# A change to a kernel

A Trainium2 kernel in raw Bass. Each change is traced through the code before it is run; then its result is given, and at the end why.

## The inputs

The reference program's inputs, by name, type and shape:

~~~text
x: float32 [128, 32, 512]
cond_512: float32 [128, 64]
L0_cond_weights: float32 [4, 32, 32, 3]
L0_cond_biases: float32 [4, 32]
L0_cond_mod_w: float32 [4, 32, 64]
L0_cond_mod_b: float32 [4, 32]
L0_ffn_w_gate_up: float32 [2752, 512]
L0_ffn_w_down: float32 [512, 1376]
L1_cond_weights: float32 [4, 32, 32, 3]
L1_cond_biases: float32 [4, 32]
L1_cond_mod_w: float32 [4, 32, 64]
L1_cond_mod_b: float32 [4, 32]
L1_ffn_up: float32 [16, 32, 128]
L1_ffn_down: float32 [16, 128, 32]
L1_ffn_perm: int32 [512]
~~~

## The kernel

This version passes the check below. Parts that the changes do not touch are left out, as marked.

~~~python
from contextlib import ExitStack
import numpy as np
import concourse.bass as bass
from concourse import mybir
F32 = mybir.dt.float32
F32R = mybir.dt.float32r
I32 = mybir.dt.int32
ALU = mybir.AluOpType
ACT = mybir.ActivationFunctionType
BATCH, CH, LEN = 128, 32, 512
P = 128
J = 4
NBLK = LEN // J
STYLE = 64
KT = 3
# ... lines 16 to 19 left out
TB = 16
TOK = TB * CH
TURNS = BATCH // TB
GB = 4
GROUPS = BATCH // GB
SUBS = TB // GB
HB = TB // 2
HN = HB * CH
INNER = NBLK - 2
TQ, TL, TU = 5, 7, 9
WINDOWS = 3 * J
FF = 1376
FCH = [(c, min(P, FF - c)) for c in range(0, FF, P)]
NF = len(FCH)
HEADS, HM = 16, 128
HPQ = P // CH
SEG = 3
# ... lines 37 to 39 left out
def compose_coefficients():
    kb = np.convolve(np.array(BLUR), np.array(BLUR)) * 2.0
# ... lines 42 to 49 left out
class Sems:
    def __init__(self, ctx, nc, L):
        def sem(name):
            return ctx.enter_context(nc.semaphore(f"{name}_{L}"))
# ... lines 54 to 62 left out
        self.piece_in = [sem(f"piece_in{i}") for i in range(4)]
# ... lines 64 to 66 left out
        self.rows_in = sem("rows_in")
        self.a4_in = sem("a4_in")
        self.res_in = [sem(f"res_in{s}") for s in range(SUBS)]
        self.out_done = [sem(f"out_done{s}") for s in range(SUBS)]
        self.e_in = [sem(f"e_in{hh}") for hh in range(2)]
        self.conv_ready = sem("conv_ready")
# ... lines 73 to 75 left out
        self.lifted = sem("lifted")
        self.kept = sem("kept")
        self.first_ready = sem("first_ready")
        self.act_done = sem("act_done")
# ... lines 80 to 85 stand in the diff
            self.hid_ready = sem("hid_ready")
            self.down_done = sem("down_done")
            self.ends_kept = sem("ends_kept")
        else:
            self.gathers = sem("gathers")
            self.onehot = sem("onehot")
            self.perm_ready = sem("perm_ready")
            self.t_high = sem("t_high")
            self.t_ready = sem("t_ready")
# ... lines 95 to 101 stand in the diff
STEP_LIFT = 36
STEP_STYLED = 47
class NetSteps:
    def __init__(self, g0, groups, vec_before, net_before):
# ... lines 106 to 109 left out
        self.before = vec_before
# ... lines 111 to 124 left out
def build(nc, d, out):
    x1_dram = nc.dram_tensor("x1_scratch", [BATCH, CH, J, NBLK], F32, kind="Internal").ap()
    x_of = [d["x0"], x1_dram]
    y_of = [x1_dram, out]
    a4_dram = [nc.dram_tensor(f"a4_rows_{L}", [BATCH, CH], F32, kind="Internal").ap() for L in range(2)]
    edge_dram = [nc.dram_tensor(f"edge_rows_{L}", [2 * SEG, J, GROUPS, GB, CH], F32, kind="Internal").ap()
                 for L in range(2)]
    MM = nc.tensor.matmul
    V = nc.vector
    with ExitStack() as top:
        def sb(name, shape, dt=F32, c=top):
            return c.enter_context(nc.sbuf_tensor(name, shape, dt))
        bank = [top.enter_context(nc.psum_tensor(f"bank{i}", [P, 512], F32)) for i in range(8)]
# ... lines 138 to 143 stand in the diff
        tg = sb("tg", [P, NTAB, GROUPS])
        bt = sb("bt", [P, 3, GROUPS])
        modb = sb("modb", [P, LAYERS])
        bias = sb("bias", [P, LAYERS])
# ... lines 148 to 158 left out
        with ExitStack() as place:
            before_rows = sb("before_rows", [P, SUBS * 512], F32, place)
        rows = sb("rows", [2 * SEG, SUBS, 512], F32R)
        pick = sb("pick", [2 * SEG, P], F32R)
        with ExitStack() as place:
            sb("before_e", [P, (2 * J + 1) * TOK - 2 * SEG * P], F32, place)
            mid_e = sb("mid_e", [P, 2 * SEG * P], F32R, place)
        taps_e = sb("taps_e", [P, WINDOWS, TOK])
        xin = sb("xin", [P, TB, NBLK])
        a4 = sb("a4", [KT * CH, TOK])
# ... lines 169 to 175 left out
        middle = taps_e[:, J - 1:2 * J + 1, :].rearrange("p w n -> p (w n)")
        fb = middle[:, 0:2048]
        pick_raw = a4[0:2 * SEG, 0:P]
# ... lines 179 to 196 left out
        def load_styles(sp, L):
            S = sems[L]
            for dst, src in ((cond, d["cond"]), (modw, d["modw"][L]), (wio, d["wio"][L]),
                             (modb[:], d["modb"][L])):
                sp.dma_start(dst, src).then_inc(S.style_in, 16)
        def load_lifts(sp, L):
            S = sems[L]
            for dst, src in ((w2r[:], d["w2r"][L]), (coef[:], d["coef"]), (w4[:], d["w4"][L]),
                             (bias[:], d["bias"][L]), (ident[:], d["ident"]), (lift1[:], d["lift1"][L]),
                             (lift3a[:], d["lift3a"][L]), (lift3b, d["lift3b"][L])):
                sp.dma_start(dst, src).then_inc(S.lift_in, 16)
        N_STYLE, N_LIFT = 4, 8
        def load_a4(q, L, t):
            q.dma_start(a4[:], a4_dram[L].rearrange("b o -> (b o)")[bass.ds(t * TOK, TOK)]
                        .partition_broadcast(KT * CH)).then_inc(sems[L].a4_in, 16)
        def spread(sp, L, hh):
            for g in range(J):
                tiles = 3 if g == 0 else 2
                for j in range(J):
                    sp.dma_start(taps_e[CH * j:CH * (j + 1), g + j:g + j + J * (tiles - 1) + 1:J,
                                        hh * HN:(hh + 1) * HN],
                                 h3[CH * g:CH * (g + 1), 0:tiles, :]).then_inc(sems[L].e_in[hh], 16)
        def style_products(pe, L, b):
            pe.wait_ge(sems[L].style_in, 16 * N_STYLE)
            for l in range(LAYERS):
                last = MM(b[:, l * BATCH:(l + 1) * BATCH], modw[:, l, :], cond, start=True, stop=True)
            last.then_inc(sems[L].prods, 1)
        def style_sums(pe, L, b):
            pe.wait_ge(sems[L].vec, STEP_SQ)
            for l in range(LAYERS):
                last = MM(b[:, l * BATCH:(l + 1) * BATCH], wsq[:, l, :, :].rearrange("p r o -> p (r o)"),
                          sq[:, l, :], start=True, stop=True)
            last.then_inc(sems[L].prods, 1)
# ... lines 230 to 291 left out
        def step(pe, L, t, n, banks):
# ... lines 293 to 295 left out
            if n > 0:
                pe.wait_ge(S.kept, STEPS * t + n)
            if st == 0:
                pe.wait_ge(S.seed, 4 * t + 2 * (hh + 1))
                MM(a[:, 0:HN], lift1[:, 0:P], r0, start=True, stop=True)
                last = MM(a[0:CH, HN:2 * HN], lift1[:, P:P + CH], r0, start=True, stop=True)
            if st == 1:
                la, lb = (x.rearrange("p a b -> p (a b)") for x in (lift2a[:], lift2b))
                for c0, m, at in ((0, P, 0), (P, 3 * CH, HN)):
                    MM(a[0:m, at:at + HN], la[:, c0:c0 + m], h1a[:], start=True, stop=False)
                    last = MM(a[0:m, at:at + HN], lb[:, c0:c0 + m], h1b, start=False, stop=True)
            if st == 2:
# ... lines 308 to 310 left out
                last = MM(b[0:CH, 0:HN], lift3a[:, 2 * P:2 * P + CH], h2a[:], start=True, stop=True)
            last.then_inc(S.lifted, 1)
# ... lines 313 to 320 left out
        def keep(dve, L, t, n, banks):
# ... lines 322 to 324 left out
            dve.wait_ge(S.lifted, STEPS * t + n + 1)
# ... lines 326 to 330 left out
            for dst, src, at, m in tiles:
                f = tab[0:m, (A2, A1, A0)[st], bass.ds(t * TB + hh * HB, HB)].unsqueeze(2).to_broadcast([m, HB, CH])
                last = V.tensor_tensor(dst.rearrange("p (b o) -> p b o", b=HB),
                                       src[0:m, at:at + HN].rearrange("p (b o) -> p b o", b=HB), f, ALU.mult)
            last.then_inc(S.kept, 1)
            if n == 0:
                first_matrix(dve, L, t, 1)
        def net_tiles(steps, one, two, ta, bd, e, banks, net_in):
            G = steps.groups
# ... lines 340 to 348 left out
        def net_products(pe, L, T, stage):
            S = sems[L]
            bd, at = T["bd"], T["steps"]
            G = at.groups
            banks = T["banks"][stage]
            def taps(dst, l, ks, moving):
                for n, (k, src) in enumerate(zip(ks, moving)):
                    last = MM(dst, bd[:, l * KT + k, :], src, start=(n == 0), stop=(n == len(ks) - 1))
                last.then_inc(S.net, 1)
# ... lines 358 to 361 left out
            if stage == 1:
                pe.wait_ge(S.net_in, T["net_in"])
# ... lines 364 to 375 left out
            if stage == 4:
                pe.wait_ge(S.vec, at.vb)
                dst = banks[0][:, 0:SEG * G * J].rearrange("p (s g j) -> p g s j", s=SEG, j=J)
                taps(dst, 3, range(KT), [T["nvb"][:, :, :, k:k + 7:2] for k in range(KT)])
            if stage == 5:
                pe.wait_ge(S.vec, at.o)
                for s in range(SEG):
                    last = nc.tensor.transpose(banks[0][0:G * J, s * P:(s + 1) * P],
                                               T["ta"][:, s * G * J:(s + 1) * G * J], ident[:])
                last.then_inc(S.net, 1)
        def net_values(dve, L, T, link, stage):
            S = sems[L]
            at = T["steps"]
            G = at.groups
            own = slice(at.g0, at.g0 + G)
            banks = T["banks"].get(stage)
            def evacuate(b, dst, g0, gn, n, fa_, fb_):
                src = b[:, 0:gn * SEG * n].rearrange("p (g s n) -> p g s n", g=gn, s=SEG)
# ... lines 394 to 407 left out
            if stage == 0:
# ... lines 409 to 411 left out
                else:
                    dve.wait_ge(sems[0].ends_kept, at.g0 + G)
# ... lines 414 to 425 left out
            if stage == 2:
                for c, (g0, gn) in enumerate(at.one_chunks):
# ... lines 428 to 430 left out
                    evacuate(banks[2 * c + 1], ny[:, g0:g0 + gn, :, 1:17:2], g0, gn, 8, A2, 1)
# ... lines 432 to 438 left out
            if stage == 3:
                for c, (g0, gn) in enumerate(at.v_chunks):
                    dve.wait_ge(S.net, at.p3 + c + 1)
                    evacuate(banks[c], nv[:, g0:g0 + gn, :, :], g0, gn, NV, A3, 2)
# ... lines 443 to 447 left out
            if stage == 4:
                dve.wait_ge(S.net, at.p4 + 1)
                src = banks[0][:, 0:SEG * G * J].rearrange("p (s g j) -> p s g j", s=SEG, j=J)
                d3 = tg[:, D3, own].unsqueeze(1).unsqueeze(3).to_broadcast([P, SEG, G, J])
                link(V.tensor_tensor(no, src, d3, ALU.mult))
                link(V.tensor_scalar(no, no, bias[:, 3:4], None, ALU.add))
                link.at(at.o)
            if stage == 5:
                dve.wait_ge(S.net, at.p5 + 1)
                src = banks[0][0:G * J, 0:SEG * P].rearrange("p (s n) -> p s n", s=SEG)
                link(V.tensor_copy(T["e"][:, 0], src))
                link(V.tensor_tensor(T["e"][:, 1], src, T["e"][:, 0].bitcast(F32), ALU.subtract))
                link.at(at.edge)
        def net_left(pe, L, T, stage):
            at = T["steps"]
            pe.wait_ge(sems[L].vec, (at.x, at.one, at.y, at.v, at.o, at.edge)[stage])
        def store_edges(sp, L, T, stored):
            at = T["steps"]
            sp.wait_ge(sems[L].vec, at.edge)
            G = at.groups
            for j in range(J):
                sp.dma_start(edge_dram[L][:, j, at.g0:at.g0 + G, :, :].rearrange("r g b o -> g r (b o)"),
                             T["e"][j * G:(j + 1) * G].rearrange("p r s n -> p (r s) n").bitcast(F32)
                             ).then_inc(sems[L].edge_out, 16)
            sp.wait_ge(sems[L].edge_out, 16 * J * stored)
        def load_x(sp, L, t):
            for j in range(J):
                sp.dma_start(xin[CH * j:CH * (j + 1), :, :],
                             x_of[L][bass.ds(t * TB, TB), :, j, :].rearrange("b c n -> c b n")
                             ).then_inc(sems[L].x_in, 16)
        def load_rows(sp, L, t):
            for j in range(J):
                sp.dma_start(rows[:].bitcast(F32).rearrange("r g (b j o) -> r (g b) j o", b=GB, j=J)[:, :, j, :],
                             edge_dram[L][:, j, bass.ds(t * SUBS, SUBS), :, :].rearrange("r g b o -> r (g b) o")
                             ).then_inc(sems[L].rows_in, 16)
        def load_res(sp, L, t, s, res):
            NR = res.shape[1]
            x_rows = x_of[L].rearrange("b c j n -> (b c) (j n)")
            sp.dma_start(res[:, s % NR, :], x_rows[bass.ds(t * TOK + s * P, P), :]).then_inc(sems[L].res_in[s % NR], 16)
        def store_out(sp, L, t, s, res):
            NR = res.shape[1]
            y_rows = y_of[L].rearrange("b c j n -> (b c) (j n)")
            sp.wait_ge(sems[L].out_ready, SUBS * t + s + 1 + OUT0)
            sp.dma_start(y_rows[bass.ds(t * TOK + s * P, P), :], res[:, s % NR, :]).then_inc(sems[L].out_done[s % NR], 16)
        def reload_res(sp, L, t, s, res):
            NR = res.shape[1]
            if L == 0:
                sp.wait_ge(sems[L].ends_kept, SUBS * t + s + 1)
            sp.wait_ge(sems[L].out_done[s % NR], 16 * (SUBS // NR * t + s // NR + 1))
            load_res(sp, L, *((t, s + NR) if s + NR < SUBS else (t + 1, s + NR - SUBS)), res)
        def sync_turn(sp, L, t, res, edges=None):
            S = sems[L]
            NR = res.shape[1]
            sp.wait_ge(S.conv_ready, SUBS * t + SUBS)
            load_x(sp, L, t + 1)
            load_rows(sp, L, t + 1)
            for hh in range(2):
                sp.wait_ge(S.kept, STEPS * t + STEPS + 3 * (hh + 1))
                spread(sp, L, hh)
            if edges is not None:
                store_edges(sp, L, edges, 2)
# ... lines 509 to 530 stand in the diff
            return MM(dst, w_lo, m_hi, start=False, stop=final)
        def z_view(z, g):
            return z[:, :, P * g:P * (g + 1)].rearrange("p j (b o) -> p b j o", b=GB)
        def z_bank(g):
            return bank[g][:, :].rearrange("p (b j o) -> p b j o", b=GB, j=J)
        def z_high_parts(act, L, t, z_hi):
            for g in range(SUBS):
                act.wait_ge(sems[L].conv_ready, SUBS * t + g + 1)
                nc.scalar.activation(z_view(z_hi, g), z_bank(g), ACT.Copy).then_inc(sems[L].z_high, 1)
        def z_low_parts(dve, L, t, z_hi, z_lo):
            for g in range(SUBS):
# ... lines 542 to 556 stand in the diff
            dn_lo = sb("dn_lo", [P, NF, LEN], F32R, ctx)
            hid = sb("hid", [P, 2, TOK], F32, ctx)
            res = sb("res0", [P, 2, TOK], F32, ctx)
            with ExitStack() as pre:
                wide = GROUPS * SEG
                two, ta, bd = (sb(f"net_{n}_0", [P, w], F32, pre)[:] for n, w in
                               (("two", wide * NZ), ("ta", wide * NZ), ("bd", LAYERS * KT * P)))
                e = sb("net_e_0", [P, 2 * SEG * P], F32R, pre)[:]
# ... lines 565 to 575 stand in the diff
            pieces += [(d["dn"][i0:i0 + m, :], dn_hi[0:m, i, :], dn_lo[0:m, i, :])
                       for i, (i0, m) in enumerate(FCH)]
            def pair(c):
                return bank[2 * (c % 2)], bank[2 * (c % 2) + 1]
            BRIDGE = {1: {1: ("style", 0)}, 2: {1: ("style", 1)}, 3: {1: ("style", 2)}, 4: {1: ("net", 1)},
# ... lines 581 to 583 left out
            NT = (GROUPS // 2) * SEG
# ... lines 585 to 592 left out
            with nc.Block() as block:
                @block.sync
                def _(sp):
                    load_styles(sp, 0)
                    sp.dma_start(pick_raw, d["pick"]).then_inc(pick_in, 16)
                    load_lifts(sp, 0)
                    sp.dma_start(xe1[:], d["xe0"]).then_inc(S.net_in, 16)
                    sp.dma_start(T["bd"], d["bd"][0]).then_inc(S.net_in, 16)
# ... lines 601 to 607 left out
                    sp.wait_ge(zeroed, 2)
                    for hh in range(2):
                        sp.wait_ge(S.kept, 3 * (hh + 1))
                        spread(sp, 0, hh)
                    store_edges(sp, 0, T, 1)
                    load_rows(sp, 0, 0)
                    sp.wait_ge(S.piece_lo, len(pieces))
                    for s in range(2):
                        load_res(sp, 0, 0, s, res)
                    with sp.Fori(0, TURNS - 1) as t:
                        sync_turn(sp, 0, t, res)
                    t = TURNS - 1
                    sp.wait_ge(S.conv_ready, SUBS * TURNS)
                    load_styles(sp, 1)
                    load_lifts(sp, 1)
                    sp.dma_start(T1["bd"], d["bd"][1]).then_inc(N.net_in, 16)
                    sp.wait_ge(N.vec, STEP_A4)
                    sp.dma_start(a4_dram[1], a4t[:]).then_inc(N.a4_out, 16)
                    sp.wait_ge(N.a4_out, 16)
                    load_a4(sp, 1, 0)
                    load_x(sp, 1, 0)
                    store_edges(sp, 1, T1, 1)
# ... lines 630 to 657 stand in the diff
                        i0, m = FCH[c]
                        if c >= 2:
                            pe.wait_ge(S.mul_done, NF * t + c - 1)
                        for which, ready in ((0, S.first_ready), (1, S.second_ready)):
                            if which == 1 and between is not None:
                                between()
                            col = which * FF + i0
                            dst = pair(c)[which][0:m, :]
                            for j in range(J):
                                last = three(dst, gu_hi[:, j, col:col + m], gu_lo[:, j, col:col + m],
                                             z_hi[:, j, :], z_lo[:, j, :], j == 0, j == J - 1)
                            last.then_inc(ready, 1)
                    def down(t, c):
                        i0, m = FCH[c]
                        pe.wait_ge(S.hid_ready, NF * t + c + 1)
                        for s in range(SUBS):
                            hi = hid_hi[0:m, c % 2, P * s:P * (s + 1)]
                            lo = hid_lo[0:m, c % 2, P * s:P * (s + 1)]
                            last = three(bank[4 + s][:, :], hi, lo, dn_hi[0:m, c, :], dn_lo[0:m, c, :],
                                         c == 0, c == NF - 1)
                            if c == NF - 1:
                                last.then_inc(S.acc_ready, 1)
                        if c < NF - 1:
                            last.then_inc(S.down_done, 1)
                    def bridge(t, c, place):
                        kind, n = BRIDGE.get(c, {}).get(place, (None, 0))
                        if kind is not None:
                            pe.wait_ge(S.mul_done, NF * t + c)
# ... lines 686 to 691 left out
                    def bridge_left(c):
                        for kind, n in BRIDGE.get(c, {}).values():
                            if kind == "style":
                                pe.wait_ge(N.vec, (STEP_SQ, STEP_SUMS, STEP_A4)[n])
                            if kind == "net":
                                net_left(pe, 1, T1, n)
# ... lines 698 to 704 stand in the diff
                        pe.wait_ge(S.z_ready, SUBS * t + SUBS)
                        for c in range(NF):
                            if more and 2 <= c <= STEPS:
                                pe.wait_ge(S.kept, STEPS * t + STEPS + c)
                            if not more:
# ... lines 710 to 714 left out
                            if c >= 1:
                                pe.wait_ge(S.mul_done, NF * t + c)
                            if more and 1 <= c < STEPS:
                                step(pe, 0, t + 1, c, other)
                            if not more:
                                bridge(t, c, 1)
                            if c == 1 and more:
                                pe.wait_ge(S.kept, STEPS * t + STEPS + 1)
# ... lines 723 to 728 stand in the diff
                    first = (bank[4], bank[5])
                    step(pe, 0, 0, 0, first)
                    step(pe, 0, 0, 1, first)
                    net_products(pe, 0, T, 1)
                    step(pe, 0, 0, 2, first)
                    step(pe, 0, 0, 3, first)
                    net_products(pe, 0, T, 2)
                    step(pe, 0, 0, 4, first)
                    step(pe, 0, 0, 5, first)
# ... lines 738 to 744 stand in the diff
                        turn(t, True)
                    turn(TURNS - 1, False)
                @block.scalar
# ... lines 748 to 754 stand in the diff
                    nc.scalar.activation(pick[:], pick_raw, ACT.Copy).then_inc(pick_ready, 1)
# ... lines 756 to 766 stand in the diff
                            load_a4(act, 0, t + 1)
                        z_high_parts(act, 0, t, z_hi)
                        for c in range(NF):
                            m = FCH[c][1]
                            act.wait_ge(S.first_ready, NF * t + c + 1)
                            if c >= 2:
                                act.wait_ge(S.hid_ready, NF * t + c - 1)
                            nc.scalar.activation(hid[0:m, c % 2, :], pair(c)[0][0:m, :], ACT.Silu).then_inc(S.act_done, 1)
                            if not more and c == 2:
                                style_root(act, 1)
# ... lines 777 to 782 stand in the diff
                    style_factors_1(dve, 0, link, bank[0])
                    style_factors_2(dve, 0, link, bank[1])
                    style_factors_3(dve, 0, link, bank[2])
                    first = (bank[4], bank[5])
                    dve.engine_nop().then_inc(S.out_ready, OUT0)
# ... lines 788 to 790 left out
                    net_values(dve, 0, T, link, 0)
                    keep(dve, 0, 0, 1, first)
                    net_values(dve, 0, T, link, 1)
# ... lines 794 to 796 left out
                    net_values(dve, 0, T, link, 2)
                    keep(dve, 0, 0, 5, first)
                    for n in range(3, 6):
                        net_values(dve, 0, T, link, n)
                    next_link = Link(dve, N.vec)
                    def bridge(c, place):
                        kind, n = BRIDGE.get(c, {}).get(place, (None, 0))
# ... lines 804 to 815 left out
                    def hidden(t, c, m):
                        k = c % 2
                        if c >= 2:
                            dve.wait_ge(S.down_done, (NF - 1) * t + c - 1)
                        V.tensor_copy(hid_hi[0:m, k, :], hid[0:m, k, :]).then_inc(S.high_done, 1)
                        dve.wait_ge(S.high_done, NF * t + c + 1)
                        V.tensor_tensor(hid_lo[0:m, k, :], hid[0:m, k, :], hid_hi[0:m, k, :].bitcast(F32),
                                        ALU.subtract).then_inc(S.hid_ready, 1)
                    def turn(t, more):
                        if more:
                            first_matrix(dve, 0, t + 1, 0)
                        z_low_parts(dve, 0, t, z_hi, z_lo)
                        if more:
                            keep(dve, 0, t + 1, 0, (bank[4], bank[5]))
                        for c in range(NF):
                            m = FCH[c][1]
                            if not more:
                                bridge(c, 0)
                            dve.wait_ge(S.act_done, NF * t + c + 1)
                            dve.wait_ge(S.second_ready, NF * t + c + 1)
                            V.tensor_tensor(hid[0:m, c % 2, :], hid[0:m, c % 2, :], pair(c)[1][0:m, :],
                                            ALU.mult).then_inc(S.mul_done, 1)
                            dve.wait_ge(S.mul_done, NF * t + c + 1)
                            hidden(t, c, m)
                            other = pair(c + 1)
                            if more and 1 <= c < STEPS:
# ... lines 842 to 865 stand in the diff
                                (("one", wide * NY), ("two", wide * NZ), ("ta", wide * NZ), ("bd", LAYERS * KT * P)))
            e = sb("net_e_1", [GROUPS // 2 * J, 2 * SEG * P], F32R, ctx)[:]
            z_hi = sb("z_hi_1", [P, J, TOK], F32R, ctx)
            z_lo = sb("z_lo_1", [P, J, TOK], F32R, ctx)
            NH = 2 * HPQ
            STEP_AT = {1: 1, 3: 2, 5: 3, 7: 4, 9: 5}
            hid = sb("hid1", [P, NH, TOK], F32, ctx)
            tp = sb("tp", [P, 2, 2, TOK], F32R, ctx)
            y_hi = sb("y_hi", [P, J, TOK], F32R, ctx)
            y_lo = sb("y_lo", [P, J, TOK], F32R, ctx)
            cbanks = (bank[6], bank[7])
            T2 = net_tiles(NetSteps(GROUPS // 2, GROUPS // 2, T1["steps"].edge, T1["steps"].p_end),
                           one, two, ta, bd, e, {1: cbanks[0:1], 2: cbanks, 3: cbanks, 4: cbanks[0:1],
                                                 5: cbanks[1:2]}, 32)
            NET_AT = {10: 1, 11: 2, 13: 3, 15: 4, 16: 5}
            obanks = (bank[0], bank[1], bank[6], bank[7])
# ... lines 882 to 891 stand in the diff
                    with sp.Fori(1, TURNS - 1) as t:
                        sync_turn(sp, 1, t, res)
                    for s in range(SUBS):
                        store_out(sp, 1, TURNS - 1, s, res)
                    for s in range(SUBS):
                        sp.wait_ge(S.out_done[s], 16 * TURNS)
                @block.gpsimd
                def _(pool):
                    G = nc.gpsimd
                    for i in range(4):
                        h = slice(4 * i, 4 * i + 4)
                        pool.wait_ge(S.piece_hi, i + 1)
                        G.tensor_tensor(up_lo[:, h, :], stage[:, h, :], up_hi[:, h, :].bitcast(F32),
                                        ALU.subtract).then_inc(S.piece_lo, 1)
                    pool.wait_ge(S.piece_in[1], 16 * 4)
                    G.tensor_copy(pcol[:], pcol_i[:]).then_inc(S.onehot, 1)
                    pool.wait_ge(S.onehot, 1)
                    for j in range(J):
                        G.tensor_scalar(scatter[:, j, :], posrow[:], pcol[:, j:j + 1], None, ALU.is_equal).then_inc(S.onehot, 1)
                @block.tensor
                def _(pe):
                    def permute(t, q):
                        if q >= 2:
                            pe.wait_ge(S.t_ready, J * t + q - 1)
                        dst = bank[q % 2][:, :]
                        for j in range(J):
                            w = gather[:, j, P * q:P * (q + 1)]
                            MM(dst, w, z_hi[:, j, :], start=(j == 0), stop=False)
                            last = MM(dst, w, z_lo[:, j, :], start=False, stop=(j == J - 1))
                        last.then_inc(S.perm_ready, 1)
                    def head_up(t, h):
# ... lines 923 to 925 left out
                        if h >= 2:
                            pe.wait_ge(S.act_done, HEADS * t + h - 1)
                        pair = h % HPQ // 2
                        own = slice(64 * pair, 64 * pair + 64)
                        MM(bank[2 + h % 2][:, :], up_hi[:, h, :], tp[:, q % 2, pair, :], start=True, stop=False)
                        MM(bank[2 + h % 2][:, :], up_lo[own, h, :], tp[own, q % 2, pair, :],
                           start=False, stop=True).then_inc(S.first_ready, 1)
                    def heads_down(t, q):
                        pe.wait_ge(S.act_done, HEADS * t + HPQ * (q + 1))
                        if q >= 2:
                            pe.wait_ge(S.y_ready, J * t + q - 1)
                        for r in range(HPQ):
                            h = HPQ * q + r
                            last = MM(bank[4 + q % 2][CH * r:CH * (r + 1), :], hd[:, h, :], hid[:, h % NH, :],
# ... lines 940 to 947 stand in the diff
                        pe.wait_ge(S.z_ready, SUBS * t + SUBS)
                        if first:
                            pe.wait_ge(S.gathers, 1 + J)
                        permute(t, 0)
                        permute(t, 1)
                        if first:
                            pe.wait_ge(S.piece_lo, 4)
                            pe.wait_ge(S.piece_in[2], 16)
                        for h in range(HEADS + 2):
                            if h < HEADS:
# ... lines 958 to 960 left out
                            if more and h in STEP_AT:
                                step(pe, 1, t + 1, STEP_AT[h], cbanks)
                            if first and h in NET_AT:
                                if NET_AT[h] == 1:
                                    pe.wait_ge(S.kept, 2 * STEPS)
                                else:
                                    net_left(pe, 1, T2, NET_AT[h] - 1)
# ... lines 968 to 970 left out
                        if more:
                            pe.wait_ge(S.kept, STEPS * t + 2 * STEPS)
                        if first:
                            net_left(pe, 1, T2, 5)
                            pe.wait_ge(S.onehot, 1 + J)
                        for qs in (range(J - 1), range(J - 1, J)):
                            for s in range(SUBS):
                                for q in qs:
                                    if s == 0:
                                        pe.wait_ge(S.y_ready, J * t + q + 1)
                                    MM(obanks[s][:, :], y_hi[:, q, P * s:P * (s + 1)], scatter[:, q, :],
                                       start=(q == 0), stop=False)
                                    last = MM(obanks[s][:, :], y_lo[:, q, P * s:P * (s + 1)], scatter[:, q, :],
# ... lines 984 to 989 stand in the diff
                    turn(TURNS - 1, False)
                def t_tail(t, q, act=None, dve=None):
                    if act is not None:
                        act.wait_ge(S.perm_ready, J * t + q + 1)
                        if q >= 2:
                            act.wait_ge(S.first_ready, HEADS * t + HPQ * (q - 1))
                        for pair in range(2):
                            own = slice(64 * pair, 64 * pair + 64)
                            nc.scalar.activation(tp[own, q % 2, pair, :], bank[q % 2][own, :], ACT.Copy).then_inc(S.t_high, 1)
                    else:
                        for pair in range(2):
                            own = slice(64 * pair, 64 * pair + 64)
                            rest = slice(64 - 64 * pair, P - 64 * pair)
                            dve.wait_ge(S.t_high, 2 * J * t + 2 * q + pair + 1)
                            last = V.tensor_tensor(tp[rest, q % 2, pair, :], bank[q % 2][own, :],
                                                   tp[own, q % 2, pair, :].bitcast(F32), ALU.subtract)
# ... lines 1006 to 1016 stand in the diff
                        h = slice(4 * i, 4 * i + 4)
                        nc.scalar.activation(up_hi[:, h, :], stage[:, h, :], ACT.Copy).then_inc(S.piece_hi, 1)
                    def turn(t, more):
                        if more:
# ... lines 1021 to 1025 left out
                        for h in range(HEADS + 2):
                            if h < HEADS:
                                act.wait_ge(S.first_ready, HEADS * t + h + 1)
                                if h >= NH:
                                    act.wait_ge(S.sum_ready, J * t + h // HPQ - 1)
                                nc.scalar.activation(hid[:, h % NH, :], bank[2 + h % 2][:, :], ACT.Gelu).then_inc(S.act_done, 1)
                            if h % 4 == 2 and 2 + h // 4 < J:
                                t_tail(t, 2 + h // 4, act=act)
                            if h >= 5 and h % 4 == 1:
                                q = (h - 5) // 4
                                act.wait_ge(S.sum_ready, J * t + q + 1)
                                nc.scalar.activation(y_hi[:, q, :], bank[4 + q % 2][:, :], ACT.Copy).then_inc(S.y_high, 1)
                    with act.Fori(0, TURNS - 1) as t:
                        turn(t, True)
                    turn(TURNS - 1, False)
                @block.vector
                def _(dve):
                    link = Link(dve, S.vec)
                    link.done = T1["steps"].edge
                    dve.engine_nop().then_inc(S.out_ready, OUT0)
                    dve.wait_ge(S.piece_in[1], 16 * 4)
                    V.tensor_copy(prow[:], prow_i[:]).then_inc(S.gathers, 1)
                    dve.wait_ge(S.gathers, 1)
                    for j in range(J):
                        V.tensor_scalar(gather[:, j, :], prow[:], poscol[:, j:j + 1], None, ALU.is_equal).then_inc(S.gathers, 1)
                    def turn(t, more, first=False):
                        if more:
                            first_matrix(dve, 1, t + 1, 0)
                        z_low_parts(dve, 1, t, z_hi, z_lo)
                        if more:
# ... lines 1056 to 1058 left out
                        for h in range(HEADS + 2):
                            if more and h in STEP_AT:
# ... lines 1061 to 1067 left out
                            if h >= 5 and h % 4 == 1:
                                q = (h - 5) // 4
                                dve.wait_ge(S.y_high, J * t + q + 1)
                                V.tensor_tensor(y_lo[:, q, :], bank[4 + q % 2][:, :], y_hi[:, q, :].bitcast(F32),
                                                ALU.subtract).then_inc(S.y_ready, 1)
                        add_residual(dve, 1, t, res, obanks)
                    turn(0, True, True)
                    with dve.Fori(1, TURNS - 1) as t:
                        turn(t, True)
                    turn(TURNS - 1, False)
def layouts(x, cond_512, w, perm, L1_ffn_up, L1_ffn_down, L0_ffn_w_gate_up, L0_ffn_w_down):
    f = np.float32
    a = {}
    a["x0"] = x.reshape(BATCH, CH, NBLK, J).transpose(0, 1, 3, 2)
    ends = np.stack([x[:, :, 0:2 * J], x[:, :, LEN - 2 * J:]], 2)
    a["xe0"] = ends.reshape(GROUPS, GB * CH, 2, 2 * J).transpose(1, 0, 2, 3)
    a["cond"] = cond_512.T
    per = {k: [] for k in ("modw", "modb", "bias", "wio", "bd", "lift1", "w2r", "lift3a", "lift3b", "w4")}
    for weights, biases, mod_w, mod_b in w:
        per["modw"].append(np.tile(mod_w.transpose(2, 0, 1), (1, 1, J)))
        per["modb"].append(np.tile(mod_b.T, (J, 1)))
        per["bias"].append(np.tile(biases.T, (GB, 1)))
        per["wio"].append(weights.transpose(2, 0, 3, 1))
        bd = np.zeros((P, LAYERS * KT, P), f)
        for l in range(LAYERS):
            for k in range(KT):
                m = weights[l, :, :, k] if l == 1 else weights[l, :, :, k].T
# ... lines 1095 to 1120 left out
    pick = np.zeros((2, SEG, P), f)
# ... lines 1122 to 1131 left out
    up = np.zeros((HPQ, CH, HEADS, HM), f)
# ... lines 1133 to 1163 left out
~~~

## The check

Each version is built for the chip and then run in the instruction-level simulator with its race detector on. The run must end, and the outputs must be finite and agree with the reference within bounds. A version can fail by a data race, a semaphore race, a deadlock, NaN or inf, wrong values, a read of memory that it has not written, or a refusal by the build. The simulator fills memory that was never written with NaN and refuses most reads of bytes that still belong to an earlier tile.

## Change 1, to the kernel above

~~~diff
--- before.py
+++ after.py
@@ -80,6 +80,7 @@
         self.acc_ready = sem("acc_ready")
         self.out_ready = sem("out_ready")
         if L == 0:
+            self.res_end_in = sem("res_end_in")
             self.second_ready = sem("second_ready")
             self.mul_done = sem("mul_done")
             self.high_done = sem("high_done")
@@ -95,7 +96,7 @@
             self.sum_ready = sem("sum_ready")
             self.y_high = sem("y_high")
             self.y_ready = sem("y_ready")
-OUT0 = 3
+OUT0 = 1
 E_DMAS = J * J
 STEPS = 6
 STEP_SQ, STEP_SUMS, STEP_TAB, STEP_A4 = 11, 12, 25, 26
@@ -138,6 +139,7 @@
         sems = [Sems(top, nc, L) for L in range(2)]
         zeroed = top.enter_context(nc.semaphore("zeroed"))
         pick_in = top.enter_context(nc.semaphore("pick_in"))
+        zeros_ready = top.enter_context(nc.semaphore("zeros_ready"))
         pick_ready = top.enter_context(nc.semaphore("pick_ready"))
         xe1 = sb("xe1", [P, GROUPS, 2, 2 * J])
         tab = sb("tab", [P, A3 + 1, BATCH])
@@ -509,22 +511,29 @@
             for s in range(SUBS):
                 store_out(sp, L, t, s, res)
                 reload_res(sp, L, t, s, res)
-        def convolve(pe, L, t):
+        def convolve(pe, L, t, zero_rows=None):
             S = sems[L]
             pe.wait_ge(S.x_in, 16 * J * t + 16 * J)
-            pe.wait_ge(S.rows_in, 16 * J * t + 16 * J)
+            if zero_rows is None:
+                pe.wait_ge(S.rows_in, 16 * J * t + 16 * J)
             for g in range(SUBS):
                 if g % 2 == 0:
                     pe.wait_ge(S.e_in[g // 2], 16 * E_DMAS * t + 16 * E_DMAS)
-                MM(bank[g][:, :], pick[:], rows[:, g, :], start=True, stop=False)
+                MM(bank[g][:, :], pick[:], rows[:, g, :] if zero_rows is None else zero_rows,
+                   start=True, stop=False)
                 for bb in range(GB):
                     b = GB * g + bb
                     dst = bank[g][0:INNER, P * bb:P * (bb + 1)].rearrange("p (j o) -> p j o", j=J)
                     for s in (-1, 0, 1):
                         last = MM(dst, xin[:, b, 1 + s:1 + s + INNER],
                                   taps_e[:, J * (1 - s):J * (2 - s), CH * b:CH * (b + 1)],
-                                  start=False, stop=(bb == GB - 1 and s == 1))
-                last.then_inc(S.conv_ready, 1)
+                                  start=False, stop=(bb == GB - 1 and s == 1 and zero_rows is None))
+                if zero_rows is None:
+                    last.then_inc(S.conv_ready, 1)
+            if zero_rows is not None:
+                pe.wait_ge(S.rows_in, 16 * J * t + 16 * J)
+                for g in range(SUBS):
+                    MM(bank[g][:, :], pick[:], rows[:, g, :], start=False, stop=True).then_inc(S.conv_ready, 1)
         def three(dst, w_hi, w_lo, m_hi, m_lo, first, final):
             MM(dst, w_hi, m_hi, start=first, stop=False)
             MM(dst, w_hi, m_lo, start=False, stop=False)
@@ -542,15 +551,33 @@
                 dve.wait_ge(sems[L].z_high, SUBS * t + g + 1)
                 V.tensor_tensor(z_view(z_lo, g), z_bank(g), z_view(z_hi, g).bitcast(F32),
                                 ALU.subtract).then_inc(sems[L].z_ready, 1)
-        def add_residual(dve, L, t, res, banks):
+        def add_residual(dve, L, t, res, banks, end=None):
             S = sems[L]
             NR = res.shape[1]
             for s in range(SUBS):
                 dve.wait_ge(S.acc_ready, SUBS * t + s + 1)
+                if end is not None and s >= 2:
+                    dve.wait_ge(S.res_end_in, 16)
+                    V.tensor_tensor(end[:, s % 2, :], banks[s][:, :], end[:, s % 2, :], ALU.add).then_inc(S.out_ready, 1)
+                    continue
                 dve.wait_ge(S.res_in[s % NR], 16 * (SUBS // NR * t + s // NR + 1))
                 V.tensor_tensor(res[:, s % NR, :], banks[s][:, :], res[:, s % NR, :], ALU.add).then_inc(S.out_ready, 1)
         with ExitStack() as ctx:
             S, N = sems
+            with ExitStack() as second:
+                up_hi = sb("up_hi", [P, HEADS, HM], F32R, second)
+                up_lo = sb("up_lo", [P, HEADS, HM], F32R, second)
+                hd = sb("hd", [HM, HEADS, CH], F32, second)
+                gather = sb("gather", [P, J, LEN], F32R, second)
+                scatter = sb("scatter", [P, J, LEN], F32R, second)
+                stage = sb("stage", [P, HEADS, HM], F32, second)
+                prow_i = sb("prow_i", [P, LEN], I32, second)
+                pcol_i = sb("pcol_i", [P, J], I32, second)
+                prow = sb("prow", [P, LEN], F32, second)
+                pcol = sb("pcol", [P, J], F32, second)
+                posrow = sb("posrow", [P, LEN], F32, second)
+                poscol = sb("poscol", [P, J], F32, second)
+                second_bytes = 4 * (4 * HEADS * HM - HEADS * HM + HEADS * CH + 2 * J * LEN + 3 * LEN + 3 * J)
             gu_hi = sb("gu_hi", [P, J, 2 * FF], F32R, ctx)
             gu_lo = sb("gu_lo", [P, J, 2 * FF], F32R, ctx)
             dn_hi = sb("dn_hi", [P, NF, LEN], F32R, ctx)
@@ -565,11 +592,14 @@
                 T = net_tiles(NetSteps(0, GROUPS, STEP_STYLED, 0), before_rows[:], two, ta, bd, e,
                               {1: bank[0:2], 2: (bank[2], bank[3], bank[6], bank[7]), 3: bank[0:4],
                                4: bank[6:7], 5: bank[7:8]}, 32)
+            with ExitStack() as place:
+                res_end = sb("res_end", [P, 2, TOK], F32, place)
             z_hi = sb("z_hi_0", [P, J, TOK], F32R, ctx)
             z_lo = sb("z_lo_0", [P, J, TOK], F32R, ctx)
             hid_hi = sb("hid_hi", [P, 2, TOK], F32R, ctx)
             hid_lo = sb("hid_lo", [P, 2, TOK], F32R, ctx)
-            stage = [hid[:, 0, :], hid[:, 1, :], res[:, 0, :], res[:, 1, :]]
+            places = [hid[:, 0, :], hid[:, 1, :], res[:, 0, :], res[:, 1, :]]
+            zero_rows = hid_lo[0:2 * SEG, 0, :]
             cuts = [(j, a, min(a + 512, 2 * FF)) for j in range(J) for a in range(0, 2 * FF, 512)]
             pieces = [(d["gu"][j, :, a:b], gu_hi[:, j, a:b], gu_lo[:, j, a:b]) for j, a, b in cuts]
             N_GU = len(pieces)
@@ -630,28 +660,36 @@
                     load_rows(sp, 1, 0)
                     sp.wait_ge(N.kept, 3)
                     spread(sp, 1, 0)
+                    sp.wait_ge(S.second_ready, NF * TURNS)
+                    x_rows = x_of[0].rearrange("b c j n -> (b c) (j n)")
+                    sp.dma_start(res_end[:], x_rows[t * TOK + 2 * P:(t + 1) * TOK, :]
+                                 .rearrange("(s p) n -> p s n", p=P)).then_inc(S.res_end_in, 16)
+                    sp.wait_ge(N.kept, 6)
+                    spread(sp, 1, 1)
                     for s in range(SUBS):
-                        store_out(sp, 0, t, s, res)
-                        if s < 2:
-                            reload_res(sp, 0, t, s, res)
+                        store_out(sp, 0, t, s, res if s < 2 else res_end)
                 @block.gpsimd
                 def _(pool):
                     for i, (src, hi, lo) in enumerate(pieces):
                         if i == 2:
                             nc.gpsimd.memset(taps_e[:, 0:J - 1, :], 0.0).then_inc(zeroed, 1)
                             nc.gpsimd.memset(taps_e[:, 2 * J + 1:3 * J, :], 0.0).then_inc(zeroed, 1)
-                        raw = stage[i % 4][0:hi.shape[0], 0:hi.shape[1]]
+                        raw = places[i % 4][0:hi.shape[0], 0:hi.shape[1]]
                         pool.wait_ge(S.piece_hi, i + 1)
                         nc.gpsimd.tensor_tensor(lo, raw, hi.bitcast(F32), ALU.subtract).then_inc(S.piece_lo, 1)
-                    with pool.Fori(0, TURNS) as t:
+                    def keep_ends(t, s, tile):
+                        pool.wait_ge(S.out_ready, SUBS * t + s + 1 + OUT0)
+                        tile = tile[:, s % 2, :].rearrange("p (j n) -> p n j", j=J)
+                        ends = xe1[:, bass.ds(t * SUBS + s, 1), :, :]
+                        for e, n0 in ((0, 0), (1, NBLK - 2)):
+                            last = nc.gpsimd.tensor_copy(ends[:, 0, e, :].rearrange("p (n j) -> p n j", j=J),
+                                                         tile[:, n0:n0 + 2, :])
+                        last.then_inc(S.ends_kept, 1)
+                    with pool.Fori(0, TURNS - 1) as t:
                         for s in range(SUBS):
-                            pool.wait_ge(S.out_ready, SUBS * t + s + 1 + OUT0)
-                            tile = res[:, s % 2, :].rearrange("p (j n) -> p n j", j=J)
-                            ends = xe1[:, bass.ds(t * SUBS + s, 1), :, :]
-                            for e, n0 in ((0, 0), (1, NBLK - 2)):
-                                last = nc.gpsimd.tensor_copy(ends[:, 0, e, :].rearrange("p (n j) -> p n j", j=J),
-                                                             tile[:, n0:n0 + 2, :])
-                            last.then_inc(S.ends_kept, 1)
+                            keep_ends(t, s, res)
+                    for s in range(SUBS):
+                        keep_ends(TURNS - 1, s, res if s < 2 else res_end)
                 @block.tensor
                 def _(pe):
                     def gate_up(t, c, between=None):
@@ -698,7 +736,6 @@
                             if kind == "step":
                                 pe.wait_ge(N.kept, n + 1)
                     def turn(t, more):
-                        convolve(pe, 0, t)
                         pe.wait_ge(S.out_ready, SUBS * t + OUT0)
                         if more:
                             step(pe, 0, t + 1, 0, (bank[4], bank[5]))
@@ -723,6 +760,11 @@
                             if c >= 1:
                                 down(t, c - 1)
                         down(t, NF - 1)
+                        pe.wait_ge(S.mul_done, NF * t + NF)
+                        if more:
+                            convolve(pe, 0, t + 1)
+                        else:
+                            convolve(pe, 1, 0)
                     style_products(pe, 0, bank[0])
                     style_sums(pe, 0, bank[1])
                     style_flip(pe, 0, bank[2])
@@ -738,7 +780,10 @@
                     net_products(pe, 0, T, 3)
                     net_products(pe, 0, T, 4)
                     net_products(pe, 0, T, 5)
+                    net_left(pe, 0, T, 3)
                     pe.wait_ge(pick_ready, 1)
+                    pe.wait_ge(zeros_ready, 1)
+                    convolve(pe, 0, 0, zero_rows)
                     net_left(pe, 0, T, 5)
                     pe.wait_ge(S.piece_lo, len(pieces))
                     with pe.Fori(0, TURNS - 1) as t:
@@ -748,7 +793,7 @@
                 def _(act):
                     def load_piece(i):
                         src, hi, lo = pieces[i]
-                        act.dma_start(stage[i % 4][0:hi.shape[0], 0:hi.shape[1]], src).then_inc(S.piece_in[i % 4], 16)
+                        act.dma_start(places[i % 4][0:hi.shape[0], 0:hi.shape[1]], src).then_inc(S.piece_in[i % 4], 16)
                     for i in range(4):
                         load_piece(i)
                     act.wait_ge(pick_in, 16)
@@ -756,11 +801,13 @@
                     style_root(act, 0)
                     for i, (src, hi, lo) in enumerate(pieces):
                         act.wait_ge(S.piece_in[i % 4], 16 * (i // 4 + 1))
-                        nc.scalar.activation(hi, stage[i % 4][0:hi.shape[0], 0:hi.shape[1]],
+                        nc.scalar.activation(hi, places[i % 4][0:hi.shape[0], 0:hi.shape[1]],
                                              ACT.Copy).then_inc(S.piece_hi, 1)
                         if i >= 1 and i + 3 < len(pieces):
                             act.wait_ge(S.piece_lo, i)
                             load_piece(i + 3)
+                    act.wait_ge(zeroed, 1)
+                    nc.scalar.activation(zero_rows, taps_e[CH:CH + 2 * SEG, 0, :], ACT.Copy).then_inc(zeros_ready, 1)
                     def turn(t, more):
                         if more:
                             act.wait_ge(S.seed, 4 * t + 4)
@@ -777,6 +824,12 @@
                     with act.Fori(0, TURNS - 1) as t:
                         turn(t, True)
                     turn(TURNS - 1, False)
+                    act.wait_ge(S.second_ready, NF * TURNS)
+                    for dst, src in ((prow_i[:], d["perm_row"].partition_broadcast(P)), (pcol_i[:], d["perm_col"]),
+                                     (posrow[:], d["pos_row"].partition_broadcast(P)), (poscol[:], d["pos_col"])):
+                        act.dma_start(dst, src).then_inc(N.piece_in[1], 16)
+                    act.dma_start(stage[:], d["up"]).then_inc(N.piece_in[0], 16)
+                    act.dma_start(hd[:], d["hd"]).then_inc(N.piece_in[2], 16)
                 @block.vector
                 def _(dve):
                     link = Link(dve, S.vec)
@@ -842,24 +895,13 @@
                                 keep(dve, 0, t + 1, c, other)
                             if not more:
                                 bridge(c, 1)
-                        add_residual(dve, 0, t, res, bank[4:8])
+                        add_residual(dve, 0, t, res, bank[4:8], None if more else res_end)
                     with dve.Fori(0, TURNS - 1) as t:
                         turn(t, True)
                     turn(TURNS - 1, False)
         with ExitStack() as ctx:
             B, S = sems
-            up_hi = sb("up_hi", [P, HEADS, HM], F32R, ctx)
-            up_lo = sb("up_lo", [P, HEADS, HM], F32R, ctx)
-            hd = sb("hd", [HM, HEADS, CH], F32, ctx)
-            gather = sb("gather", [P, J, LEN], F32R, ctx)
-            scatter = sb("scatter", [P, J, LEN], F32R, ctx)
-            stage = sb("stage", [P, HEADS, HM], F32, ctx)
-            prow_i = sb("prow_i", [P, LEN], I32, ctx)
-            pcol_i = sb("pcol_i", [P, J], I32, ctx)
-            prow = sb("prow", [P, LEN], F32, ctx)
-            pcol = sb("pcol", [P, J], F32, ctx)
-            posrow = sb("posrow", [P, LEN], F32, ctx)
-            poscol = sb("poscol", [P, J], F32, ctx)
+            sb("second_tiles", [P, second_bytes // 4], F32, ctx)
             res = sb("res1", [P, SUBS, TOK], F32, ctx)
             wide = (GROUPS // 2) * SEG
             one, two, ta, bd = (sb(f"net_{n}_1", [P, w], F32, ctx)[:] for n, w in
@@ -882,10 +924,8 @@
             with nc.Block() as block:
                 @block.sync
                 def _(sp):
-                    sp.wait_ge(S.kept, STEPS)
-                    spread(sp, 1, 1)
                     for s in range(2):
-                        sp.wait_ge(B.out_done[s], 16 * 2 * TURNS)
+                        sp.wait_ge(B.out_done[s], 16 * (2 * TURNS))
                     for s in range(SUBS):
                         load_res(sp, 1, 0, s, res)
                     sync_turn(sp, 1, 0, res, T2)
@@ -940,8 +980,6 @@
                                       start=True, stop=True)
                         last.then_inc(S.sum_ready, 1)
                     def turn(t, more, first=False):
-                        pe.wait_ge(S.out_ready, SUBS * t + OUT0 - 2)
-                        convolve(pe, 1, t)
                         pe.wait_ge(S.out_ready, SUBS * t + OUT0)
                         if more:
                             step(pe, 1, t + 1, 0, cbanks)
@@ -984,6 +1022,9 @@
                                               start=False, stop=(q == J - 1))
                                 if q == J - 1:
                                     last.then_inc(S.acc_ready, 1)
+                        if more:
+                            pe.wait_ge(S.out_ready, SUBS * t + 2 + OUT0)
+                            convolve(pe, 1, t + 1)
                     turn(0, True, True)
                     with pe.Fori(1, TURNS - 1) as t:
                         turn(t, True)
@@ -1006,11 +1047,8 @@
                         last.then_inc(S.t_ready, 1)
                 @block.scalar
                 def _(act):
-                    for dst, src in ((prow_i[:], d["perm_row"].partition_broadcast(P)), (pcol_i[:], d["perm_col"]),
-                                     (posrow[:], d["pos_row"].partition_broadcast(P)), (poscol[:], d["pos_col"])):
-                        act.dma_start(dst, src).then_inc(S.piece_in[1], 16)
-                    act.dma_start(stage[:], d["up"]).then_inc(S.piece_in[0], 16)
-                    act.dma_start(hd[:], d["hd"]).then_inc(S.piece_in[2], 16)
+                    for s in range(2):
+                        act.wait_ge(B.out_done[s], 16 * (2 * TURNS))
                     act.dma_start(T2["bd"], d["bd"][1]).then_inc(S.net_in, 16)
                     act.wait_ge(S.piece_in[0], 16)
                     for i in range(4):
~~~

### Trace

1. Hunks, in order.
- New semaphore `res_end_in` for layer 0.
- `OUT0` goes from 3 to 1.
- New semaphore `zeros_ready`.
- `convolve` gets `zero_rows`: a zero matmul opens each of banks 0-3, and the `rows` product closes it.
- `add_residual` gets `end` for s = 2, 3.
- The second layer's weight tiles are placed on the bytes of `gu_hi` and `gu_lo`, with `second_bytes`.
- `res_end` overlays the start of `z_hi`; `stage` becomes `places`; `zero_rows` is a slice of `hid_lo`.
- Sync, last turn: load of `res_end`, `spread(sp, 1, 1)` moved up, four stores.
- Pool: `keep_ends`, with the last turn split off.
- PE: convolutions move to the end of the preceding turn, in both layers.
- ACT: the zero copy, and prefetches after `second_ready`.
- Layer 1: `second_tiles` holds the space; waits change.

2. `OUT0`. DVE adds 1 at the start and 4 per turn, so after t turns the count is 4t + 1. `pe.wait_ge(S.out_ready, SUBS * t + OUT0)` therefore means that every earlier residual add is done. Stores and `keep_ends` wait for 4t + s + 2, which is the add of s itself. The old `OUT0 - 2` wait is gone with its block.

3. Prologue convolution, PSUM. Banks 0-3 served stage 3, and stages 4 and 5 use banks 6 and 7. `net_left(pe, 0, T, 3)` waits for `at.v`, the mark of stage 3's values, before the first write. The first matmul has `start=True` on all 128 partitions and 512 columns, so every bit is set. The tap products then add, and the final `rows` product adds with `start=False`. The sum is the same. `conv_ready` is raised only by that last product, so four increments remain four.

4. Is `zero_rows` written while the network still uses those bytes? ACT waits for `zeroed` and the pieces, not for the network. In words from the common base: `z_hi` 0-2048, `z_lo` to 4096, `hid_hi` to 5120, and `hid_lo` from 5120. The network tiles there are `two` and `ta` of 96 x NZ each, `bd` of 4 x 3 x 128 = 1536, and `e` of 768. The definition of NZ is left out. Stage 4 reads `k:k + 7:2`, thus 9 positions; a four-tap blur needs 12 before it, a three-tap convolution 14, and another blur 17, which matches `1:17:2`. With NZ = 14 the end is 2688 + 1536 + 768 = 4992, below 5120. The inferred size leaves the slice free.

5. Is the source really zero? It is `taps_e[CH:CH + 6, 0, :]`. The first memset writes windows 0-2 and raises `zeroed` to 1. `spread` writes partitions 32-63 (j = 1) at windows g + 1 and up, never window 0. ACT writes an F32R tile, legal for the F32R product with `pick`, and `zeros_ready` orders the PE read. The next writer of `hid_lo` is DVE in `hidden`, behind PE products that follow this convolution.

6. Could the prologue lock up? ACT reaches the zero copy after `style_root`, whose style work on DVE and PE comes before the convolution, and after all 35 pieces, which wait for Pool and DMA. The `rows_in` wait needs `store_edges`, hence DVE stage 5, hence PE stage 5, issued before the convolution. Nothing there waits for `conv_ready`.

7. Layer 0 steady turns. At the end of turn t, PE waits for `mul_done` 11t + 11: DVE has read the pair banks, and ACT's reads precede through `act_done`. `convolve(pe, 0, t + 1)` needs x, rows and spreads of t + 1, which Sync issues after `conv_ready` 4t + 4 and `kept` 6t + 9 and 6t + 12. The steps for t + 1 ran before the c loop (step 0) and at c = 1 to 5 of the same turn. For t = 0 and t = 6 the numbers hold. ACT overwrites `z_hi` only after `conv_ready`, and PE's `gate_up` reads are earlier in its order; the Trainium skill says matmuls complete in program order.

8. Last turn of layer 0. `res_end` covers `z_hi` words 0-1024. Its load waits for `second_ready` = 11 x 8, the last `gate_up` read. DVE waits for `res_end_in` 16. The slice has 256 rows, split as (s p), so s = 2, 3 land at indices 0, 1, matching `s % 2`. The `res_in` values for s = 0, 1 come from turn 6's reload. Stores raise each `out_done` to 16 x 16, the value waited for in both second-block queues; only the full total is used while two stores share a semaphore.

9. `convolve(pe, 1, 0)`: it needs `spread(sp, 1, 1)`, now after `N.kept` 6. Those steps sit in the bridges, which PE issues before. `store_edges(sp, 1, T1, 1)` has already waited for T1's end, so the middle of `taps_e` is free. Bridge banks are evacuated by the same waits. No later store is needed, so no cycle forms. The last `down` is issued before this convolution, so `conv_ready` also covers the `dn_hi` reads when layer 1's z tiles overlay them.

10. Prefetched tiles. `gu_hi` and `gu_lo` cover 22016 words; the twelve tiles of `second`, the prefetched ones among them, take about 12300. Their last readers are PE `gate_up`, done at `second_ready` 88. `piece_in[1]` gets four DMAs, and the waits use 64. `res1` and T2 follow in the same dead area; they are loaded after `out_done`.

11. Does `second_tiles` cover what it must? Tiles: 3 x 2048 + 512 + 2 x 2048 + 3 x 512 + 3 x 4 = 12300 words, and the formula gives 6144 + 512 + 4096 + 1536 + 12 = 12300. If the allocator rounded each 16-byte tile up to 32 bytes, `poscol` would pass the end (49216 against 49216 and up) and meet `res1`, whose load nothing orders with DVE's read. The printed lines do not show any rounding, so this stays an open risk and not a finding.

12. Layer 1 turns. `convolve(pe, 1, t + 1)` waits for `out_ready` 4t + 3, the adds of s = 0, 1, which read banks 0 and 1. Banks 2 and 3 were read by Gelu, and `heads_down` waited for `act_done` 16(t + 1). Banks 6 and 7, still read by DVE, are not written until the next `out_ready` 4(t + 1) + 1. Permute reads of z precede on PE. Sync's waits match; turn 0's `store_edges(T2)` comes after the spreads.

13. Pool: the loop to 7 turns plus the tail makes 32 `ends_kept`, as before. Its reads of `res_end` follow `out_ready`, and no later writer of that tile exists in layer 0.

14. Weighing. No race, count mismatch or cycle was followed to a failure. The riskiest new access is the write of `zero_rows` over the network area, closed by the 4992 < 5120 placement, which rests on an inferred NZ. Next is the rounding at `poscol`. The forecast is that the version passes, with a data race as the likeliest alternative.

Verdict before the run: it passes the check (chance of passing: 66 in 100).

### Result

The version failed with a data race.

~~~text
RaceCondition: Single-core race (core 0)
WRITE(res1) without proper synchronization with prior op WRITE(poscol) that updates piece_in1_1 to 64, but this WRITE only waited on piece_in1_1 >= 0. Both are SDMA packets (numbered per (queue, engine) ring, over the whole run, in the order their producers registered them): prior is packets on HWDGE queue of Activation (qActDynamicHW) engines 0,1,2,3,4,5,6,7,8,9,10,11,12,13,14,15 (#45 on engine 0); current is packets on HWDGE queue of SP (qSPDynamicHW) engines 0,1,2,3,4,5,6,7,8,9,10,11,12,13,14,15 (#463 on engine 0): different DMA queues, and nothing but a waited semaphore orders packets acro [cut]
Prior Instruction I-2136 : ACT DMACopy out=[dt.float32@poscol_set:[[4, 128], [1, 4]]] in=[dt.float32@in_pos_col_set:[[4, 128], [1, 4]]] queue=qActDynamicHW mode=Copy oob_is_err=True cce_op=AluOpType.bypass single_packet=False ant_dge_precooked=True  update:S[piece_in1_1]+=16
Current Instruction I-2983 :  SP DMACopy wait:S[out_done1_0]>=256 out=[dt.float32@res1_set:[[2048, 128], [1, 512]]] in=[dt.float32@x1_scratch_set:[[512, 128], [1, 512]]] queue=qSPDynamicHW mode=Copy oob_is_err=True cce_op=AluOpType.bypass single_packet=False ant_dge_precooked=True  update:S[res_in0_1]+=16
~~~

## Trying a fix

Step 11 already names this risk: the allocator evidently pads 16-byte `pcol_i`, `pcol` and `poscol` to 32 bytes. `poscol` then starts at byte 49216, where `res1` begins once the 49200 bytes of `second_tiles` are rounded up. `second_bytes` must count eight words for each; a wait would leave the overlap.

~~~diff
--- before.py
+++ after.py
@@ -578,5 +578,5 @@
                 posrow = sb("posrow", [P, LEN], F32, second)
                 poscol = sb("poscol", [P, J], F32, second)
-                second_bytes = 4 * (4 * HEADS * HM - HEADS * HM + HEADS * CH + 2 * J * LEN + 3 * LEN + 3 * J)
+                second_bytes = 4 * (4 * HEADS * HM - HEADS * HM + HEADS * CH + 2 * J * LEN + 3 * LEN + 3 * 2 * J)
             gu_hi = sb("gu_hi", [P, J, 2 * FF], F32R, ctx)
             gu_lo = sb("gu_lo", [P, J, 2 * FF], F32R, ctx)
~~~

The reservation becomes 12312 words or 49248 bytes, the padded end of `poscol`, so `res1` starts beyond every prefetched tile. The original layer 1 held the same twelve tiles separately, so its space total only returns to the earlier one. No semaphore count changes. The remaining risk is a second race in layer 1 that the first message hid, such as one over `T2` or a later convolution; the traced waits make that unlikely. Chance of passing: 87 in 100.

The patched version passed the check.

The run confirms that the larger reservation ends the reported race, and with it the 32-byte padding: 64-byte padding would put `poscol` at 49280, where the enlarged `second_tiles` would end. It prints no value for the NZ that step 4 inferred, but the race detector reported nothing over `zero_rows`. The patched version was not run on a chip. The patch cures the fault by making the bytes disjoint. It adds no wait and gives up no prefetch or other part of the change.

## Why change 1 failed

A placeholder, with its own padding, must reach the padded end of the last tile that it stands for. Before the change, `poscol` and `res1` were allocated in one live context, which kept them apart.

A chip would be harmed. The Trainium skill (DMA: Bandwidth & Descriptors) says that only a completion semaphore that is waited for orders such DMAs. Even in the usual order, `res1` data can replace `poscol` before DVE builds `gather`.

The trace in hindsight. Step 11 is where the trace went wrong. It found the exact pair and the exact address ("49216 against 49216"), then wrote that rounding was not shown and left "an open risk and not a finding". A placeholder made from an unpadded sum is safe only if padding adds nothing that matters; that was taken as the likelier case without support. The printed code gave the warning: three 16-byte tiles stand among large ones, and the sum allows them no padding.

Step 10 helped the miss. It says that `res1` is "loaded after `out_done`" and that "the waits use 64", but the 64 is waited for by the readers of the prefetched tiles, not by the SP queue that loads `res1`. Step 14 then ranked the inferred size of NZ above this risk.

The other recounted numbers hold: 35 pieces, 22016 words, `out_done` 16 x 16 and 32 `ends_kept`.

To carry over. When one placeholder stands in for several separately allocated SBUF tiles, compare its padded end with the last tile's padded end, not with the sum of raw sizes. Where the next tile can overlap one of them, check that its first write is ordered after the earlier tile's load and after its readers.
